# Two-sided sparse feature transform with clipping, then four dense layers

A Trainium2 kernel in raw Bass, and a series of changes to it. Each change is traced through the code, then its result is given.

The kernel scores 2048 positions in four pairs of chunks, one chunk of 512 positions per side. For 320 positions of a chunk the vector engine makes one-hot rows, the tensor engine counts them, and the scalar engine turns the counts into `multihot`; the other 192 positions are summed from `feature_rows` by accumulating gathers on gpsimd. The feature weights arrive in `stages`, are scaled by a power of two and split into a high and a low fp16 half in `split`, which has two slots indexed by `n % 2`; the tensor engine transposes each of 20 sections into `layer` banks, and the halves are copied to `weights`. The products are clipped into `hidden0` and pass through four dense layers. Semaphores alone order the engines: `high_split` and `low_split` count written halves, `high_turned` and `low_turned` count transposed ones, and `high_placed` and `low_placed` count copied ones.

## The inputs

The reference program's inputs, by name, type and shape:

~~~text
r_white_indices: int32 [2048, 30]
r_black_indices: int32 [2048, 30]
L0_rec_ft_w: float32 [512, 4476]
L0_rec_w1: float32 [512, 1024]
L0_rec_b1: float32 [512]
L0_rec_w2: float32 [256, 512]
L0_rec_b2: float32 [256]
L0_rec_w3: float32 [128, 256]
L0_rec_b3: float32 [128]
L0_rec_wo: float32 [1, 128]
L0_rec_bo: float32 [1]
~~~

## The kernel

This version passes the check below.

~~~python
import concourse.bass as bass
from concourse import mybir
from contextlib import ExitStack
SIDES = 2
ACTIVE = 30
FEATURES = 4476
HIDDEN = 512
BATCH = 2048
TILE = 128
HIGHS = -(-FEATURES // TILE)
PADDED = HIGHS * TILE
CHUNK = 512
PAIRS = BATCH // CHUNK
ROWS = 4
CHAINS = 3
GATHERED = CHAINS * TILE // SIDES
COUNTED = CHUNK - GATHERED
QUADS = COUNTED // ROWS
ALL_QUADS = SIDES * PAIRS * QUADS
INDEX_PART = (ALL_QUADS - QUADS) // 2
PAIRS_OF_INDICES = ROWS * ACTIVE
GROUP = 4
GROUPS = QUADS // GROUP
COUNTS = HIGHS * ROWS
COUNT_STRIDE = 256
UNIT_TILES = HIDDEN // TILE
SECTIONS = 5
SECTION = HIGHS // SECTIONS
SECTION_COLUMNS = SECTION * TILE
RING = 5
H1 = 512
H2 = 256
H3 = 128
MAX_FLOAT_EXPONENT_PAIR = 254
SCALED_EXPONENT = 14
def nnue_kernel(nc, indices, gather_indices, code_table, unit_matrix, ft_w, feature_rows, w1, w2, w3, biases, bo, out):
    F32, F16, I32 = mybir.dt.float32, mybir.dt.float16, mybir.dt.int32
    ALU, ACT, AX = mybir.AluOpType, mybir.ActivationFunctionType, mybir.AxisListType
    ctx = ExitStack()
    with ctx:
        def sb(name, shape, dt):
            return ctx.enter_context(nc.sbuf_tensor(name, shape, dt))
        def pb(name, shape, dt):
            return ctx.enter_context(nc.psum_tensor(name, shape, dt))
        def sem(name):
            return ctx.enter_context(nc.semaphore(name))
        weights = sb("weights", [TILE, 2, HIGHS, HIDDEN], F16)
        multihot_region = sb("multihot_region", [TILE, (HIGHS * COUNTED * (SIDES - 1) + 2 * 2 * PADDED)], F16)
        multihot = [multihot_region[:, HIGHS * COUNTED * i:HIGHS * COUNTED * (i + 1)]
                    .rearrange("p (k n) -> p k n", n=COUNTED) for i in range(SIDES)]
        mlp_region = sb("mlp_region", [TILE, 8 * H1 + 4 * H2 + 2 * H3], F32)
        hidden_region = sb("hidden_region", [TILE, H1 // TILE + SIDES * UNIT_TILES, CHUNK], F32)
        hidden1 = hidden_region[:, 0:H1 // TILE, :]
        hidden0 = hidden_region[:, H1 // TILE:, :]
        small_region = sb("small_region", [TILE, 2 * 2 * SECTION_COLUMNS], F16)
        high_hot = sb("high_hot", [PAIRS_OF_INDICES, RING, COUNTS, GROUP], F16)
        low_hot = sb("low_hot", [PAIRS_OF_INDICES, RING, TILE, GROUP], F16)
        high = sb("high", [PAIRS_OF_INDICES, ALL_QUADS], F16)
        low = sb("low", [PAIRS_OF_INDICES, ALL_QUADS], F16)
        codes = sb("codes", [PAIRS_OF_INDICES, COUNTS + TILE, GROUP], F16)
        high_codes = codes[:, 0:COUNTS, :]
        low_codes = codes[:, COUNTS:COUNTS + TILE, :]
        section_largest = sb("section_largest", [TILE, UNIT_TILES, SECTIONS], F32)
        largest = sb("largest", [TILE, UNIT_TILES], F32)
        power = sb("power", [TILE, UNIT_TILES], I32)
        unscale = sb("unscale", [TILE, UNIT_TILES], F32)
        scale = sb("scale", [TILE, UNIT_TILES], F32)
        bias = sb("bias", [TILE, 8], F32)
        bias_out = sb("bias_out", [1, 1], F32)
        listed = sb("listed", [TILE, PAIRS, CHAINS, ACTIVE], I32)
        equal = sb("equal", [TILE, CHAINS, ACTIVE, ACTIVE - 1], F16)
        repeated = sb("repeated", [TILE, CHAINS, ACTIVE], F16)
        rows_wanted = sb("rows_wanted", [TILE, CHAINS, ACTIVE], I32)
        sums = [sb(f"sums{chain}", [TILE, HIDDEN], F32) for chain in range(CHAINS)]
        unit_matrix32 = sb("unit_matrix32", [TILE, TILE], F32)
        hidden_words = hidden_region[:, :, :].rearrange("p k n -> p (k n)")
        stages = [hidden_words[:, hidden_words.shape[1] - PADDED:]]
        stages += [multihot_region[:, HIGHS * COUNTED + 2 * PADDED * i:HIGHS * COUNTED + 2 * PADDED * (i + 1)]
                   .bitcast(F32) for i in range(2)]
        stages += [mlp_region[:, 0:PADDED]]
        w1_sb = mlp_region[:, 0:8 * H1].rearrange("p (k n) -> p k n", n=H1)
        w2_sb = mlp_region[:, 8 * H1:8 * H1 + 4 * H2].rearrange("p (k n) -> p k n", n=H2)
        w3_sb = mlp_region[:, 8 * H1 + 4 * H2:].rearrange("p (k n) -> p k n", n=H3)
        index = hidden_words[0:PAIRS_OF_INDICES, 0:ALL_QUADS].bitcast(I32)
        high_int = hidden_words[0:PAIRS_OF_INDICES, ALL_QUADS:ALL_QUADS + INDEX_PART].bitcast(I32)
        identity_at = hidden_words.shape[1] - PADDED - TILE // 2
        identity = hidden_words[:, identity_at:identity_at + TILE // 2].bitcast(F16)
        assert ALL_QUADS + INDEX_PART <= identity_at and identity_at + TILE // 2 <= H1 // TILE * CHUNK
        split = small_region[:, :].rearrange("p (s h n) -> p s h n", s=2, h=2)
        hidden2 = small_region[:, 0:2 * 2 * CHUNK].bitcast(F32).rearrange("p (k n) -> p k n", n=CHUNK)
        hidden3 = small_region[:, 4 * CHUNK:6 * CHUNK].bitcast(F32)
        scores = hidden2[0:1, 0, :]
        transform_banks = pb("transform", [TILE, 2, CHUNK], F32)
        transform = transform_banks[:, :, 0:COUNTED]
        counts = pb("counts", [TILE, 2, GROUP, COUNT_STRIDE], F32)
        layer = pb("layer", [TILE, 2, CHUNK], F32)
        turned = [layer[:, i, :].bitcast(F16)[:, 0:SECTION_COLUMNS] for i in range(2)]
        index_loaded = sem("index_loaded")
        codes_loaded = sem("codes_loaded")
        identity_loaded = sem("identity_loaded")
        first_stage_loaded = [sem(f"first_stage{s}_loaded") for s in range(SECTIONS)]
        stage_loaded = [None] + [sem(f"stage{m}_loaded") for m in range(1, UNIT_TILES)]
        mlp_loaded = sem("mlp_loaded")
        bias_loaded = sem("bias_loaded")
        pad_cleared = sem("pad_cleared")
        index_steps = sem("index_steps")
        onehots_ready = sem("onehots_ready")
        counted = sem("counted")
        multihot_ready = sem("multihot_ready")
        maxima_found = sem("maxima_found")
        scale_steps = sem("scale_steps")
        listed_loaded = sem("listed_loaded")
        equal_cleared = sem("equal_cleared")
        repeat_steps = sem("repeat_steps")
        rows_ready = sem("rows_ready")
        gathered = [sem(f"gathered{chain}") for chain in range(CHAINS)]
        sums_turned = sem("sums_turned")
        sums_clipped = sem("sums_clipped")
        high_split = sem("high_split")
        low_split = sem("low_split")
        high_turned = sem("high_turned")
        low_turned = sem("low_turned")
        high_placed = sem("high_placed")
        low_placed = sem("low_placed")
        transform_done = sem("transform_done")
        transform_read = sem("transform_read")
        hidden0_ready = sem("hidden0_ready")
        layer_done = sem("layer_done")
        layer_read = sem("layer_read")
        stored = sem("stored")
        LAYER_BANKS = H1 // TILE + H2 // TILE + H3 // TILE + 1
        block = ctx.enter_context(nc.Block())
        @block.sync
        def _(sp):
            sp.dma_start(index, indices).then_inc(index_loaded, 16)
            for s in range(SECTIONS):
                columns = slice(s * SECTION_COLUMNS, min((s + 1) * SECTION_COLUMNS, FEATURES))
                sp.dma_start(stages[0][:, columns], ft_w[0:TILE, columns]).then_inc(first_stage_loaded[s], 16)
            for m in range(1, UNIT_TILES):
                sp.dma_start(stages[m][:, 0:FEATURES], ft_w[m * TILE:(m + 1) * TILE, :])\
                    .then_inc(stage_loaded[m], 16)
            sp.dma_start(listed[:, :, :, :], gather_indices).then_inc(listed_loaded, 16)
            sp.wait_ge(high_split, UNIT_TILES * SECTIONS)
            sp.wait_ge(low_split, UNIT_TILES * SECTIONS)
            sp.dma_start(w1_sb, w1).then_inc(mlp_loaded, 16)
            sp.dma_start(w2_sb, w2).then_inc(mlp_loaded, 16)
            sp.dma_start(w3_sb, w3).then_inc(mlp_loaded, 16)
            with sp.Fori(0, PAIRS) as pair:
                sp.wait_ge(layer_read, LAYER_BANKS * pair + LAYER_BANKS)
                sp.dma_start(out[0:1, bass.ds(pair * CHUNK, CHUNK)], scores).then_inc(stored, 16)
            sp.wait_ge(stored, 16 * PAIRS)
        @block.gpsimd
        def _(pool):
            for stage in stages:
                nc.gpsimd.memset(stage[:, FEATURES:PADDED], 0.0).then_inc(pad_cleared, 1)
            nc.gpsimd.memset(equal[:, :, :, :], 0.0).then_inc(equal_cleared, 1)
            nc.gpsimd.memset(unit_matrix32[:, :], 0.0).then_inc(equal_cleared, 1)
            pool.wait_ge(equal_cleared, 2)
            nc.gpsimd.affine_select(out=unit_matrix32[:, :], in_=unit_matrix32[:, :], compare_op=ALU.not_equal,
                                    fill=1.0, base=0, pattern=[[-1, TILE]], channel_multiplier=1)\
                .then_inc(equal_cleared, 1)
            with pool.Fori(0, PAIRS) as pair:
                pool.wait_ge(rows_ready, pair + 1)
                for j in range(ACTIVE):
                    for chain in range(CHAINS):
                        if j:
                            pool.wait_ge(gathered[chain], 16 * ACTIVE * pair + 16 * j)
                        pool.nop(nofuse=True)
                        nc.gpsimd.indirect_dma_start(
                            out=sums[chain][:, :], out_offset=None, in_=feature_rows,
                            in_offset=bass.IndirectOffsetOnAxis(ap=rows_wanted[:, chain, j:j + 1], axis=0),
                            compute_op=ALU.add if j else ALU.bypass).then_inc(gathered[chain], 16)
        @block.vector
        def _(dve):
            def split_indices(part, first, size):
                quads = slice(first, first + size)
                to = slice(0, size)
                nc.vector.tensor_scalar(high_int[:, to], index[:, quads], 7, None,
                                        ALU.arith_shift_right).then_inc(index_steps, 1)
                dve.wait_ge(index_steps, 3 * part + 1)
                nc.vector.tensor_copy(high[:, quads], high_int[:, to]).then_inc(index_steps, 1)
                dve.wait_ge(index_steps, 3 * part + 2)
                nc.vector.scalar_tensor_tensor(out=low[:, quads], in0=high[:, quads], scalar=-float(TILE),
                                               in1=index[:, quads], op0=ALU.mult, op1=ALU.add)\
                    .then_inc(index_steps, 1)
                dve.wait_ge(index_steps, 3 * part + 3)
            def compare(group, slot, ring_full=True):
                if ring_full:
                    dve.wait_ge(counted, group - (RING - 1))
                quads = bass.ds(group * GROUP, GROUP)
                nc.vector.tensor_tensor(
                    high_hot[:, slot, :, :], high_codes,
                    high[:, quads].unsqueeze(1).to_broadcast([PAIRS_OF_INDICES, COUNTS, GROUP]), ALU.is_equal)
                nc.vector.tensor_tensor(
                    low_hot[:, slot, :, :], low_codes,
                    low[:, quads].unsqueeze(1).to_broadcast([PAIRS_OF_INDICES, TILE, GROUP]), ALU.is_equal)\
                    .then_inc(onehots_ready, 1)
            def section_maximum(m, s):
                if m == 0:
                    dve.wait_ge(first_stage_loaded[s], 16)
                else:
                    dve.wait_ge(stage_loaded[m], 16)
                dve.wait_ge(pad_cleared, m + 1)
                nc.vector.tensor_reduce(section_largest[:, m, s:s + 1],
                                        stages[m][:, s * SECTION_COLUMNS:(s + 1) * SECTION_COLUMNS], AX.X,
                                        ALU.max, apply_absolute_value=True).then_inc(maxima_found, 1)
            def weight_scale(m):
                dve.wait_ge(maxima_found, SECTIONS * (m + 1))
                column = slice(m, m + 1)
                nc.vector.tensor_reduce(largest[:, column], section_largest[:, m, :], AX.X, ALU.max)\
                    .then_inc(scale_steps, 1)
                dve.wait_ge(scale_steps, 4 * m + 1)
                nc.vector.tensor_scalar(power[:, column], largest[:, column].bitcast(I32), 0xFF << 23, None,
                                        ALU.bitwise_and).then_inc(scale_steps, 1)
                dve.wait_ge(scale_steps, 4 * m + 2)
                nc.vector.tensor_scalar(unscale[:, column].bitcast(I32), power[:, column],
                                        float((SCALED_EXPONENT + 1) << 23), float(SCALED_EXPONENT << 23),
                                        ALU.max, ALU.subtract).then_inc(scale_steps, 1)
                dve.wait_ge(scale_steps, 4 * m + 3)
                nc.vector.tensor_scalar(scale[:, column].bitcast(I32), unscale[:, column].bitcast(I32),
                                        -1.0, float(MAX_FLOAT_EXPONENT_PAIR << 23),
                                        ALU.mult, ALU.add).then_inc(scale_steps, 1)
                dve.wait_ge(scale_steps, 4 * m + 4)
            def split_low(n):
                m, s = divmod(n, SECTIONS)
                dve.wait_ge(high_split, n + 1)
                if n >= 2:
                    dve.wait_ge(low_turned, n - 1)
                nc.vector.scalar_tensor_tensor(
                    out=split[:, n % 2, 1, :], in0=stages[m][:, s * SECTION_COLUMNS:(s + 1) * SECTION_COLUMNS],
                    scalar=scale[:, m:m + 1], in1=split[:, n % 2, 0, :],
                    op0=ALU.mult, op1=ALU.subtract).then_inc(low_split, 1)
            def place_low(n):
                m, s = divmod(n, SECTIONS)
                dve.wait_ge(low_turned, n + 1)
                nc.vector.tensor_copy(weights[:, 1, s * SECTION:(s + 1) * SECTION, m * TILE:(m + 1) * TILE],
                                      turned[1].rearrange("p (k n) -> p k n", n=TILE))\
                    .then_inc(low_placed, 1)
            def find_rows(pair):
                for d in range(1, ACTIVE):
                    last = nc.vector.tensor_tensor(
                        equal[:, :, d:ACTIVE, d - 1], listed[:, bass.ds(pair, 1), :, d:ACTIVE].squeeze(1),
                        listed[:, bass.ds(pair, 1), :, 0:ACTIVE - d].squeeze(1), ALU.is_equal)
                last.then_inc(repeat_steps, 1)
                dve.wait_ge(repeat_steps, 2 * pair + 1)
                nc.vector.tensor_reduce(repeated[:, :, :], equal[:, :, :, :], AX.X, ALU.max)\
                    .then_inc(repeat_steps, 1)
                dve.wait_ge(repeat_steps, 2 * pair + 2)
                nc.vector.scalar_tensor_tensor(
                    out=rows_wanted[:, :, :], in0=repeated[:, :, :], scalar=float(FEATURES),
                    in1=listed[:, bass.ds(pair, 1), :, :].squeeze(1), op0=ALU.mult, op1=ALU.max)\
                    .then_inc(rows_ready, 1)
            def clip_sums(pair):
                for chain in range(CHAINS):
                    dve.wait_ge(sums_turned, CHAINS * pair + chain + 1)
                    if chain < SIDES:
                        to = hidden0[:, UNIT_TILES * chain:UNIT_TILES * (chain + 1), COUNTED:COUNTED + TILE]
                        units = layer[:, chain, :].rearrange("p (m n) -> p m n", n=TILE)
                    else:
                        to = hidden0[:, :, COUNTED + TILE:CHUNK].rearrange("p (s m) n -> p s m n", s=SIDES)
                        units = transform_banks[:, 0, :].rearrange("p (m s n) -> p s m n", s=SIDES, m=UNIT_TILES)
                    nc.vector.tensor_scalar(to, units, 1.0, -1.0, ALU.min, ALU.max).then_inc(sums_clipped, 1)
            def clip(unit_tile, bank, row, m):
                dve.wait_ge(transform_done, unit_tile + 1)
                nc.vector.tensor_scalar(hidden0[:, row, 0:COUNTED], transform[:, bank, :],
                                        unscale[:, bass.ds(m, 1)], 1.0, ALU.mult, ALU.min)\
                    .then_inc(transform_read, 1)
                dve.wait_ge(transform_read, unit_tile + 1)
                nc.vector.tensor_scalar(hidden0[:, row, 0:COUNTED], hidden0[:, row, 0:COUNTED], -1.0, None, ALU.max)\
                    .then_inc(hidden0_ready, 1)
            dve.wait_ge(index_loaded, 16)
            split_indices(0, 0, QUADS)
            dve.wait_ge(codes_loaded, 16)
            for g in range(EARLY_GROUPS):
                compare(g, g % RING, g >= RING)
                for section in EARLY_MAXIMA.get(g, ()):
                    section_maximum(0, section)
            weight_scale(0)
            for g in extra_groups():
                compare(g, g % RING)
            split_low(0)
            for s in range(SECTIONS):
                if s + 1 < SECTIONS:
                    split_low(s + 1)
                for g in second_groups(s):
                    compare(g, g % RING)
                if s > 0:
                    place_low(s - 1)
            for s in range(SECTIONS):
                for g in third_groups(s):
                    compare(g, g % RING)
                section_maximum(1, s)
                if s == LAST_PLACED_AT:
                    place_low(SECTIONS - 1)
            weight_scale(1)
            split_low(SECTIONS)
            dve.wait_ge(listed_loaded, 16)
            dve.wait_ge(equal_cleared, 1)
            for g in first_chunk_groups(0):
                compare(GROUPS + g, g % RING)
            for n in range(UNIT_TILES * SECTIONS):
                m, s = divmod(n, SECTIONS)
                if n == ROWS_AT:
                    find_rows(0)
                for section in LATER_MAXIMA.get(n, ()):
                    section_maximum(*section)
                    if section[1] == SECTIONS - 1:
                        weight_scale(section[0])
                for t in turned_after(n):
                    if t + 1 < UNIT_TILES * SECTIONS:
                        split_low(t + 1)
                if n + 1 < UNIT_TILES * SECTIONS:
                    for g in first_chunk_groups(n + 1):
                        compare(GROUPS + g, g % RING)
                for t in turned_after(n):
                    place_low(t)
                if n == SECTIONS - 1:
                    split_indices(1, QUADS, INDEX_PART)
                    split_indices(2, QUADS + INDEX_PART, INDEX_PART)
                if s == SECTIONS - 1:
                    clip(m, m % 2, m, m)
            def products_of(chunk, side):
                with dve.Fori(0, UNIT_TILES // 2) as half:
                    for parity in range(2):
                        m = 2 * half + parity
                        for j in range(TILE_GROUPS * parity, TILE_GROUPS * (parity + 1)):
                            compare(GROUPS * chunk + GROUPS + 2 * TILE_GROUPS * half + j, j % RING)
                        clip(UNIT_TILES * chunk + m, parity, UNIT_TILES * side + m, m)
            with dve.Fori(0, PAIRS - 1) as pair:
                products_of(2 * pair + 1, 1)
                clip_sums(pair)
                find_rows(pair + 1)
                products_of(2 * pair + 2, 0)
            for m in range(UNIT_TILES):
                clip(UNIT_TILES * (2 * PAIRS - 1) + m, m % 2, UNIT_TILES + m, m)
            clip_sums(PAIRS - 1)
        @block.scalar
        def _(act):
            act.dma_start(codes[:, :, :], code_table).then_inc(codes_loaded, 16)
            act.dma_start(identity, unit_matrix).then_inc(identity_loaded, 16)
            act.dma_start(bias[:, :], biases).then_inc(bias_loaded, 16)
            act.dma_start(bias_out[:, :], bo).then_inc(bias_loaded, 16)
            def place_multihot(group, bank, quad_columns, side):
                act.wait_ge(counted, group + 1)
                nc.scalar.activation(
                    multihot[side][:, :, quad_columns].rearrange("p h (q b) -> p h q b", b=ROWS),
                    counts[:, bank, :, 0:COUNTS].rearrange("p q (h b) -> p h q b", b=ROWS),
                    ACT.Sign).then_inc(multihot_ready, 1)
            def split_high(n):
                m, s = divmod(n, SECTIONS)
                if s == 0:
                    act.wait_ge(scale_steps, 4 * m + 4)
                if n >= 2:
                    act.wait_ge(low_split, n - 1)
                    act.wait_ge(high_turned, n - 1)
                columns = slice(s * SECTION_COLUMNS, (s + 1) * SECTION_COLUMNS)
                nc.scalar.activation(split[:, n % 2, 0, :], stages[m][:, columns], ACT.Copy,
                                     scale=scale[:, m:m + 1]).then_inc(high_split, 1)
            def place_high(n):
                m, s = divmod(n, SECTIONS)
                act.wait_ge(high_turned, n + 1)
                nc.scalar.activation(weights[:, 0, s * SECTION:(s + 1) * SECTION, m * TILE:(m + 1) * TILE],
                                     turned[0].rearrange("p (k n) -> p k n", n=TILE), ACT.Copy)\
                    .then_inc(high_placed, 1)
            def columns_of(g):
                return slice(g * GROUP * ROWS, (g + 1) * GROUP * ROWS)
            def columns_at(g):
                return bass.ds(g * (GROUP * ROWS), GROUP * ROWS)
            for g in range(EARLY_GROUPS):
                place_multihot(g, g % 2, columns_of(g), 0)
            split_high(0)
            split_high(1)
            for s in range(SECTIONS):
                place_high(s)
                if s + 2 < SECTIONS:
                    split_high(s + 2)
                for g in second_groups(s):
                    place_multihot(g, g % 2, columns_of(g), 0)
            for s in range(SECTIONS):
                for g in third_groups(s):
                    place_multihot(g, g % 2, columns_of(g), 0)
            split_high(SECTIONS)
            split_high(SECTIONS + 1)
            for n in range(UNIT_TILES * SECTIONS):
                groups = first_chunk_groups(n)
                if groups and groups[0] == 0:
                    act.wait_ge(low_split, 3 * SECTIONS)
                for g in groups:
                    place_multihot(GROUPS + g, g % 2, columns_of(g), 1)
                for t in turned_after(n):
                    place_high(t)
                    if t + 2 < UNIT_TILES * SECTIONS:
                        split_high(t + 2)
            def place_groups(first_group, side):
                with act.Fori(0, UNIT_TILES // 2) as half:
                    for j in range(2 * TILE_GROUPS):
                        g = 2 * TILE_GROUPS * half + j
                        place_multihot(first_group + g, j % 2, columns_at(g), side)
            def relu_bank(pair, bank_number, to):
                act.wait_ge(layer_done, LAYER_BANKS * pair + bank_number + 1)
                nc.scalar.activation(to, layer[:, bank_number % 2, :], ACT.Relu,
                                     bias=bias[:, bank_number:bank_number + 1]).then_inc(layer_read, 1)
            def relu_layers(pair):
                for t in range(H1 // TILE):
                    relu_bank(pair, t, hidden1[:, t, :])
                for t in range(H2 // TILE):
                    relu_bank(pair, 4 + t, hidden2[:, t, :])
                relu_bank(pair, 6, hidden3)
            def score(pair):
                act.wait_ge(layer_done, LAYER_BANKS * pair + LAYER_BANKS)
                nc.scalar.activation(scores, layer[0:1, 1, :], ACT.Identity, bias=bias_out[:, :])\
                    .then_inc(layer_read, 1)
            act.wait_ge(bias_loaded, 32)
            with act.Fori(0, PAIRS - 1) as pair:
                place_groups(GROUPS * (2 * pair + 2), 0)
                relu_layers(pair)
                place_groups(GROUPS * (2 * pair + 3), 1)
                score(pair)
                act.wait_ge(stored, 16 * pair + 16)
            relu_layers(PAIRS - 1)
            score(PAIRS - 1)
        @block.tensor
        def _(pe):
            def count(group, slot, bank, first=False):
                pe.wait_ge(onehots_ready, group + 1)
                if not first:
                    pe.wait_ge(multihot_ready, group - 1)
                for q in range(GROUP):
                    last = nc.tensor.matmul(counts[:, bank, q, 0:COUNTS], low_hot[:, slot, :, q],
                                            high_hot[:, slot, :, q], start=True, stop=True)
                last.then_inc(counted, 1)
            def turn(n):
                for part, was_placed, was_turned in ((0, high_placed, high_turned), (1, low_placed, low_turned)):
                    if part == 0:
                        pe.wait_ge(high_split, n + 1)
                    else:
                        pe.wait_ge(low_split, n + 1)
                    if n:
                        pe.wait_ge(was_placed, n)
                    for k in range(SECTION):
                        last = nc.tensor.transpose(turned[part][:, k * TILE:(k + 1) * TILE],
                                                   split[:, n % 2, part, k * TILE:(k + 1) * TILE],
                                                   identity)
                    last.then_inc(was_turned, 1)
            def multiply(side, units, bank, s, positions=slice(0, COUNTED), between=()):
                between = list(between)
                for k in range(s * SECTION, (s + 1) * SECTION):
                    for part in range(2):
                        last = nc.tensor.matmul(transform[:, bank, positions], weights[:, part, k, units],
                                                multihot[side][:, k, positions],
                                                start=(k == 0 and part == 0),
                                                stop=(k == HIGHS - 1 and part == 1))
                    if between and (k - s * SECTION) % 2 == 1:
                        count(*between.pop(0))
                for group in between:
                    count(*group)
                return last
            for g in range(EARLY_GROUPS):
                count(g, g % RING, g % 2, first=g < 2)
            pe.wait_ge(identity_loaded, 16)
            first_half = slice(0, COUNTED // 2)
            second_half = slice(COUNTED // 2, COUNTED)
            def multiply_first_half(s):
                if s == 0:
                    pe.wait_ge(multihot_ready, GROUPS // 2)
                pe.wait_ge(high_placed, s + 1)
                pe.wait_ge(low_placed, s + 1)
                multiply(0, slice(0, TILE), 0, s, first_half, [(g, g % RING, g % 2) for g in third_groups(s)])
            for s in range(SECTIONS):
                turn(s)
                for g in second_groups(s):
                    count(g, g % RING, g % 2)
                if s >= SECTIONS - HALF_FROM:
                    multiply_first_half(s - (SECTIONS - HALF_FROM))
            for s in range(HALF_FROM, SECTIONS):
                multiply_first_half(s)
            pe.wait_ge(multihot_ready, GROUPS)
            for n in range(UNIT_TILES * SECTIONS):
                m, s = divmod(n, SECTIONS)
                if m >= 2 and s == 0:
                    pe.wait_ge(transform_read, m - 1)
                if m > 0:
                    pe.wait_ge(high_placed, n + 1)
                    pe.wait_ge(low_placed, n + 1)
                last = multiply(0, slice(m * TILE, (m + 1) * TILE), m % 2, s,
                                slice(0, COUNTED) if m > 0 else second_half,
                                [(GROUPS + g, g % RING, g % 2) for g in first_chunk_groups(n)])
                if s == SECTIONS - 1:
                    last.then_inc(transform_done, 1)
                for t in turned_after(n):
                    turn(t)
            def multiply_chunk(chunk, side):
                with pe.Fori(0, UNIT_TILES // 2) as half:
                    pe.wait_ge(multihot_ready, GROUPS * chunk + GROUPS)
                    for parity in range(2):
                        m = 2 * half + parity
                        pe.wait_ge(transform_read, UNIT_TILES * chunk + m - 1)
                        counts_made = 0
                        for s in range(SECTIONS):
                            last = multiply(side, bass.ds(m * TILE, TILE), parity, s)
                            if s == SECTIONS - 1:
                                last.then_inc(transform_done, 1)
                            while counts_made < TILE_GROUPS * (s + 1) // SECTIONS:
                                j = TILE_GROUPS * parity + counts_made
                                count(GROUPS * chunk + GROUPS + 2 * TILE_GROUPS * half + j, j % RING, j % 2)
                                counts_made += 1
            def dense(pair, bank_number, weight, activation, inputs_ready, before):
                tiles = len(weight)
                pe.wait_ge(inputs_ready, before)
                for k in range(tiles):
                    if k == tiles - 1:
                        pe.wait_ge(inputs_ready, before + 1)
                    last = nc.tensor.matmul(layer[:, bank_number % 2, :], weight[k], activation[:, k, :],
                                            start=(k == 0), stop=(k == tiles - 1))
                last.then_inc(layer_done, 1)
            def turn_sums(pair):
                for chain in range(CHAINS):
                    pe.wait_ge(gathered[chain], 16 * ACTIVE * pair + 16 * ACTIVE)
                    if chain == 2:
                        pe.wait_ge(transform_read, SIDES * UNIT_TILES * (pair + 1) - 1)
                    bank = layer[:, chain, :] if chain < 2 else transform_banks[:, 0, :]
                    for m in range(UNIT_TILES):
                        last = nc.tensor.transpose(bank[:, m * TILE:(m + 1) * TILE],
                                                   sums[chain][:, m * TILE:(m + 1) * TILE], unit_matrix32[:, :])
                    last.then_inc(sums_turned, 1)
            def later_layers(pair):
                banks = LAYER_BANKS * pair
                pe.wait_ge(sums_clipped, CHAINS * pair + CHAINS)
                for t in range(H1 // TILE):
                    if t >= 2:
                        pe.wait_ge(layer_read, banks + t - 1)
                    dense(pair, t, [w1_sb[:, k, t * TILE:(t + 1) * TILE] for k in range(SIDES * UNIT_TILES)],
                          hidden0, hidden0_ready, SIDES * UNIT_TILES * pair + 7)
                for t in range(H2 // TILE):
                    if t == 1:
                        pe.wait_ge(layer_read, banks + 4)
                    dense(pair, 4 + t, [w2_sb[:, k, t * TILE:(t + 1) * TILE] for k in range(H1 // TILE)],
                          hidden1, layer_read, banks + 3)
                dense(pair, 6, [w3_sb[:, k, :] for k in range(H2 // TILE)], hidden2, layer_read, banks + 5)
            def output_layer(pair):
                pe.wait_ge(layer_read, LAYER_BANKS * pair + 7)
                nc.tensor.matmul(layer[0:1, 1, :], bias[:, 7:8], hidden3, start=True, stop=True)\
                    .then_inc(layer_done, 1)
            pe.wait_ge(mlp_loaded, 48)
            pe.wait_ge(equal_cleared, 3)
            pe.wait_ge(bias_loaded, 32)
            with pe.Fori(0, PAIRS - 1) as pair:
                multiply_chunk(2 * pair + 1, 1)
                turn_sums(pair)
                later_layers(pair)
                multiply_chunk(2 * pair + 2, 0)
                output_layer(pair)
            pe.wait_ge(layer_read, LAYER_BANKS * (PAIRS - 1))
            pe.wait_ge(multihot_ready, GROUPS * SIDES * PAIRS)
            for m in range(UNIT_TILES):
                pe.wait_ge(transform_read, UNIT_TILES * (SIDES * PAIRS - 1) + m - 1)
                for s in range(SECTIONS):
                    last = multiply(1, slice(m * TILE, (m + 1) * TILE), m % 2, s)
                last.then_inc(transform_done, 1)
            turn_sums(PAIRS - 1)
            later_layers(PAIRS - 1)
            output_layer(PAIRS - 1)
TILE_GROUPS = GROUPS // UNIT_TILES
assert 2 * TILE_GROUPS % RING == 0
EARLY_GROUPS = 8
LATE_GROUPS = EARLY_GROUPS + 2 * SECTIONS
EARLY_MAXIMA = {3: (0, 1), 4: (2,), 5: (3, 4)}
LATER_MAXIMA = {n: ((2 + n // SECTIONS, n % SECTIONS),) for n in range(2 * SECTIONS)}
ROWS_AT = 0
LAST_PLACED_AT = 3
def extra_groups():
    return ()
def second_groups(s):
    return range(EARLY_GROUPS + 2 * s, EARLY_GROUPS + 2 * s + 2)
def third_groups(s):
    if s < HALF_FROM:
        return range(0)
    rest, steps, s = GROUPS - LATE_GROUPS, SECTIONS - HALF_FROM, s - HALF_FROM
    return range(LATE_GROUPS + rest * s // steps, LATE_GROUPS + rest * (s + 1) // steps)
HALF_FROM = 3
def turned_after(n):
    def through(n):
        return max(SECTIONS, min(UNIT_TILES * SECTIONS, n + 3 + (n >= 7) + (n >= 9)))
    return range(through(n - 1), through(n))
def first_chunk_groups(n):
    first, last = 11, UNIT_TILES * SECTIONS
    if n < first:
        return range(0)
    return range(GROUPS * (n - first) // (last - first), GROUPS * (n - first + 1) // (last - first))
def kernel(**inputs):
    import numpy as np
    import concourse.bacc as bacc
    from concourse.bass_utils import run_bass_kernel_spmd
    def counted(name):
        a = np.asarray(inputs[name]).reshape(PAIRS, CHUNK, ACTIVE)[:, :COUNTED]
        a = a.reshape(PAIRS, QUADS, ROWS, ACTIVE)
        return a.transpose(2, 3, 0, 1).reshape(PAIRS_OF_INDICES, PAIRS, QUADS)
    def gathered(name):
        return np.asarray(inputs[name]).reshape(PAIRS, CHUNK, ACTIVE)[:, COUNTED:].transpose(1, 0, 2)
    white, black = gathered("r_white_indices"), gathered("r_black_indices")
    chains = [white[:TILE], black[:TILE], np.concatenate([white[TILE:], black[TILE:]])]
    def both(side):
        return np.ascontiguousarray(np.stack([side("r_white_indices"), side("r_black_indices")], axis=2))
    def tiled(name):
        a = np.asarray(inputs["L0_rec_" + name]).T
        return np.ascontiguousarray(a.reshape(-1, TILE, a.shape[1]).transpose(1, 0, 2))
    def columns(name):
        return np.asarray(inputs["L0_rec_" + name]).reshape(-1, TILE).T
    owner = np.arange(PAIRS_OF_INDICES)[:, None, None] // ACTIVE
    high_codes = np.where(np.arange(ROWS)[None, None, :] == owner, np.arange(HIGHS)[None, :, None], -1)
    low_codes = np.broadcast_to(np.arange(TILE), (PAIRS_OF_INDICES, TILE))
    codes = np.concatenate([high_codes.reshape(PAIRS_OF_INDICES, COUNTS), low_codes], axis=1)
    arrays = {
        "indices": both(counted).reshape(PAIRS_OF_INDICES, ALL_QUADS),
        "gather_indices": np.ascontiguousarray(np.stack(chains, axis=2)),
        "codes": np.repeat(codes[:, :, None], GROUP, axis=2).astype(np.float16),
        "identity": np.eye(TILE, dtype=np.float16),
        "ft_w": np.ascontiguousarray(inputs["L0_rec_ft_w"]),
        "feature_rows": np.pad(np.asarray(inputs["L0_rec_ft_w"]).T, ((0, 1), (0, 0))),
        "w1": tiled("w1"), "w2": tiled("w2"), "w3": tiled("w3"),
        "biases": np.ascontiguousarray(np.concatenate(
            [columns("b1"), columns("b2"), columns("b3"), columns("wo")], axis=1)),
        "bo": np.asarray(inputs["L0_rec_bo"]).reshape(1, 1),
    }
    nc = bacc.Bacc("TRN2", target_bir_lowering=False, num_devices=1)
    args = {name: nc.dram_tensor(f"{name}_dram", a.shape, mybir.dt.from_np(a.dtype), kind="ExternalInput").ap()
            for name, a in arrays.items()}
    out = nc.dram_tensor("scores_dram", (1, BATCH), mybir.dt.float32, kind="ExternalOutput").ap()
    nnue_kernel(nc, *args.values(), out)
    result = run_bass_kernel_spmd(nc, [{f"{name}_dram": a for name, a in arrays.items()}], core_ids=[0])
    return result.results[0]["scores_dram"].reshape(BATCH)
~~~

## The check

Each version is built for the chip and then run in the instruction-level simulator with its race detector on. The run must end, and the outputs must be finite and agree with the reference within bounds. A version can fail by a data race (a PSUM bank conflict among them), a semaphore race, a deadlock, NaN or inf, wrong values, a read of memory that it has not written, or a refusal by the build. The simulator fills memory that was never written with NaN and refuses most reads of bytes that still belong to an earlier tile.

## Change 1, to the kernel above

~~~diff
--- before.py
+++ after.py
@@ -118,6 +118,8 @@
         sums_clipped = sem("sums_clipped")
         high_split = sem("high_split")
         low_split = sem("low_split")
+        pool_split = sem("pool_split")
+        section_scaled = sem("section_scaled")
         high_turned = sem("high_turned")
         low_turned = sem("low_turned")
         high_placed = sem("high_placed")
@@ -129,6 +131,11 @@
         layer_read = sem("layer_read")
         stored = sem("stored")
         LAYER_BANKS = H1 // TILE + H2 // TILE + H3 // TILE + 1
+        def wait_low_split(engine, n):
+            if n > 0:
+                engine.wait_ge(low_split, vector_splits(n))
+            if n in POOL_SECTIONS:
+                engine.wait_ge(pool_split, POOL_SECTIONS.index(n) + 1)
         block = ctx.enter_context(nc.Block())
         @block.sync
         def _(sp):
@@ -141,7 +148,7 @@
                     .then_inc(stage_loaded[m], 16)
             sp.dma_start(listed[:, :, :, :], gather_indices).then_inc(listed_loaded, 16)
             sp.wait_ge(high_split, UNIT_TILES * SECTIONS)
-            sp.wait_ge(low_split, UNIT_TILES * SECTIONS)
+            wait_low_split(sp, UNIT_TILES * SECTIONS - 1)
             sp.dma_start(w1_sb, w1).then_inc(mlp_loaded, 16)
             sp.dma_start(w2_sb, w2).then_inc(mlp_loaded, 16)
             sp.dma_start(w3_sb, w3).then_inc(mlp_loaded, 16)
@@ -159,6 +166,17 @@
             nc.gpsimd.affine_select(out=unit_matrix32[:, :], in_=unit_matrix32[:, :], compare_op=ALU.not_equal,
                                     fill=1.0, base=0, pattern=[[-1, TILE]], channel_multiplier=1)\
                 .then_inc(equal_cleared, 1)
+            for i, n in enumerate(POOL_SECTIONS):
+                m, s = divmod(n, SECTIONS)
+                section = stages[m][:, s * SECTION_COLUMNS:(s + 1) * SECTION_COLUMNS]
+                pool.wait_ge(high_split, n + 1)
+                nc.gpsimd.tensor_scalar(section, section, scale[:, m:m + 1], 1.0, ALU.mult, ALU.mult)\
+                    .then_inc(section_scaled, 1)
+                pool.wait_ge(section_scaled, i + 1)
+                if n >= 2:
+                    pool.wait_ge(low_turned, n - 1)
+                nc.gpsimd.tensor_tensor(split[:, n % 2, 1, :], section, split[:, n % 2, 0, :],
+                                        ALU.subtract).then_inc(pool_split, 1)
             with pool.Fori(0, PAIRS) as pair:
                 pool.wait_ge(rows_ready, pair + 1)
                 for j in range(ACTIVE):
@@ -223,6 +241,8 @@
                 dve.wait_ge(scale_steps, 4 * m + 4)
             def split_low(n):
                 m, s = divmod(n, SECTIONS)
+                if n in POOL_SECTIONS:
+                    return
                 dve.wait_ge(high_split, n + 1)
                 if n >= 2:
                     dve.wait_ge(low_turned, n - 1)
@@ -351,7 +371,7 @@
                 if s == 0:
                     act.wait_ge(scale_steps, 4 * m + 4)
                 if n >= 2:
-                    act.wait_ge(low_split, n - 1)
+                    wait_low_split(act, n - 2)
                     act.wait_ge(high_turned, n - 1)
                 columns = slice(s * SECTION_COLUMNS, (s + 1) * SECTION_COLUMNS)
                 nc.scalar.activation(split[:, n % 2, 0, :], stages[m][:, columns], ACT.Copy,
@@ -384,7 +404,7 @@
             for n in range(UNIT_TILES * SECTIONS):
                 groups = first_chunk_groups(n)
                 if groups and groups[0] == 0:
-                    act.wait_ge(low_split, 3 * SECTIONS)
+                    wait_low_split(act, 3 * SECTIONS - 1)
                 for g in groups:
                     place_multihot(GROUPS + g, g % 2, columns_of(g), 1)
                 for t in turned_after(n):
@@ -434,7 +454,7 @@
                     if part == 0:
                         pe.wait_ge(high_split, n + 1)
                     else:
-                        pe.wait_ge(low_split, n + 1)
+                        wait_low_split(pe, n)
                     if n:
                         pe.wait_ge(was_placed, n)
                     for k in range(SECTION):
@@ -564,6 +584,9 @@
 assert 2 * TILE_GROUPS % RING == 0
 EARLY_GROUPS = 8
 LATE_GROUPS = EARLY_GROUPS + 2 * SECTIONS
+POOL_SECTIONS = (2, 4, 6)
+def vector_splits(n):
+    return n + 1 - sum(p <= n for p in POOL_SECTIONS)
 EARLY_MAXIMA = {3: (0, 1), 4: (2,), 5: (3, 4)}
 LATER_MAXIMA = {n: ((2 + n // SECTIONS, n % SECTIONS),) for n in range(2 * SECTIONS)}
 ROWS_AT = 0
~~~

The change moves the low-half split of sections 2, 4 and 6 from `split_low` to gpsimd, which scales `stages[m]` in place, signals on `pool_split`, and has readers wait through `wait_low_split`. Two things are to be checked: whether every section's low half is complete before `turn` transposes it, and whether section 6 of `stages[1]` has been read for the last time before `multihot[1]` overwrites it.

`wait_low_split` waits on `low_split` only `if n > 0`, and on `pool_split` only for members of `POOL_SECTIONS = (2, 4, 6)`. Section 0 is neither, so `wait_low_split(pe, 0)` emits nothing. `split_low(0)` on the vector engine still writes `split[:, 0, 1, :]`, released by `high_split` at 1. `turn(0)` needs only that same count for its seven high transposes; its seven low ones follow with no wait, since `if n:` is false too. Those reads of `small_region` are unordered against the write.

`wait_low_split(act, 0)` is empty as well, so `split_high(2)` can overwrite `split[:, 0, 0, :]` under `split_low(0)`. That is met later, because `place_high(0)` stands before it on the scalar queue.

`multihot[1]` starts at the bytes of `stages[1]` and is first written at `n == 11`. `split_high(8)`, issued at `n == 4`, waits for `pool_split` at 3, posted by the subtraction of section 6. The Trainium skill, "PSUM — Partial Sum Buffer", calls ScalarE's queue strict FIFO, so this overwrite is ordered. Section 0's low half is not.

Verdict: it fails with a data race.

Result: the version failed with a data race.

~~~text
RaceCondition: Single-core race (core 0)
READ(small_region) without proper synchronization with prior op WRITE(small_region) which is DVE instruction #29, but this READ is only synchronized with DVE instructions through #28.
Prior Instruction I-683 : DVE TensorScalarPtr wait:S[high_split]>=1 out=[dt.float16@small_region_set+896:[[3584, 128], [1, 896]]] in=[dt.float32@hidden_region_set+1664:[[6144, 128], [1, 896]], dt.float32@scale_set:[[4, 128], [1, 1]], dt.float16@small_region_set:[[3584, 128], [1, 896]]] op0=AluOpType.mult reverse0=False op1=AluOpType.subtract reverse1=False apply_transpose=False is_tensor_scalar_addr=False is_scalar_tensor_tensor=True is_tensor_tensor_scan=False negate_second_output=False  update:S[low_split]++1
[cut]
~~~

## Change 2, to the kernel above

~~~diff
--- before.py
+++ after.py
@@ -118,6 +118,8 @@
         sums_clipped = sem("sums_clipped")
         high_split = sem("high_split")
         low_split = sem("low_split")
+        pool_split = sem("pool_split")
+        section_scaled = sem("section_scaled")
         high_turned = sem("high_turned")
         low_turned = sem("low_turned")
         high_placed = sem("high_placed")
@@ -129,6 +131,11 @@
         layer_read = sem("layer_read")
         stored = sem("stored")
         LAYER_BANKS = H1 // TILE + H2 // TILE + H3 // TILE + 1
+        def wait_low_split(engine, n):
+            if n > 0:
+                engine.wait_ge(low_split, vector_splits(n))
+            if n in POOL_SECTIONS:
+                engine.wait_ge(pool_split, POOL_SECTIONS.index(n) + 1)
         block = ctx.enter_context(nc.Block())
         @block.sync
         def _(sp):
@@ -141,7 +148,7 @@
                     .then_inc(stage_loaded[m], 16)
             sp.dma_start(listed[:, :, :, :], gather_indices).then_inc(listed_loaded, 16)
             sp.wait_ge(high_split, UNIT_TILES * SECTIONS)
-            sp.wait_ge(low_split, UNIT_TILES * SECTIONS)
+            wait_low_split(sp, UNIT_TILES * SECTIONS - 1)
             sp.dma_start(w1_sb, w1).then_inc(mlp_loaded, 16)
             sp.dma_start(w2_sb, w2).then_inc(mlp_loaded, 16)
             sp.dma_start(w3_sb, w3).then_inc(mlp_loaded, 16)
@@ -159,6 +166,17 @@
             nc.gpsimd.affine_select(out=unit_matrix32[:, :], in_=unit_matrix32[:, :], compare_op=ALU.not_equal,
                                     fill=1.0, base=0, pattern=[[-1, TILE]], channel_multiplier=1)\
                 .then_inc(equal_cleared, 1)
+            for i, n in enumerate(POOL_SECTIONS):
+                m, s = divmod(n, SECTIONS)
+                section = stages[m][:, s * SECTION_COLUMNS:(s + 1) * SECTION_COLUMNS]
+                pool.wait_ge(high_split, n + 1)
+                nc.gpsimd.tensor_scalar(section, section, scale[:, m:m + 1], 1.0, ALU.mult, ALU.mult)\
+                    .then_inc(section_scaled, 1)
+                pool.wait_ge(section_scaled, i + 1)
+                if n >= 2:
+                    pool.wait_ge(low_turned, n - 1)
+                nc.gpsimd.tensor_tensor(split[:, n % 2, 1, :], section, split[:, n % 2, 0, :],
+                                        ALU.subtract).then_inc(pool_split, 1)
             with pool.Fori(0, PAIRS) as pair:
                 pool.wait_ge(rows_ready, pair + 1)
                 for j in range(ACTIVE):
@@ -223,6 +241,8 @@
                 dve.wait_ge(scale_steps, 4 * m + 4)
             def split_low(n):
                 m, s = divmod(n, SECTIONS)
+                if n in POOL_SECTIONS:
+                    return
                 dve.wait_ge(high_split, n + 1)
                 if n >= 2:
                     dve.wait_ge(low_turned, n - 1)
@@ -351,7 +371,7 @@
                 if s == 0:
                     act.wait_ge(scale_steps, 4 * m + 4)
                 if n >= 2:
-                    act.wait_ge(low_split, n - 1)
+                    wait_low_split(act, n - 2)
                     act.wait_ge(high_turned, n - 1)
                 columns = slice(s * SECTION_COLUMNS, (s + 1) * SECTION_COLUMNS)
                 nc.scalar.activation(split[:, n % 2, 0, :], stages[m][:, columns], ACT.Copy,
@@ -384,7 +404,7 @@
             for n in range(UNIT_TILES * SECTIONS):
                 groups = first_chunk_groups(n)
                 if groups and groups[0] == 0:
-                    act.wait_ge(low_split, 3 * SECTIONS)
+                    wait_low_split(act, 3 * SECTIONS - 1)
                 for g in groups:
                     place_multihot(GROUPS + g, g % 2, columns_of(g), 1)
                 for t in turned_after(n):
@@ -434,7 +454,7 @@
                     if part == 0:
                         pe.wait_ge(high_split, n + 1)
                     else:
-                        pe.wait_ge(low_split, n + 1)
+                        wait_low_split(pe, n)
                     if n:
                         pe.wait_ge(was_placed, n)
                     for k in range(SECTION):
@@ -564,6 +584,9 @@
 assert 2 * TILE_GROUPS % RING == 0
 EARLY_GROUPS = 8
 LATE_GROUPS = EARLY_GROUPS + 2 * SECTIONS
+POOL_SECTIONS = (2, 4)
+def vector_splits(n):
+    return n + 1 - sum(p <= n for p in POOL_SECTIONS)
 EARLY_MAXIMA = {3: (0, 1), 4: (2,), 5: (3, 4)}
 LATER_MAXIMA = {n: ((2 + n // SECTIONS, n % SECTIONS),) for n in range(2 * SECTIONS)}
 ROWS_AT = 0
~~~

The change hands the low-half split of sections 2 and 4 to gpsimd, counted on `pool_split`, and replaces direct `low_split` waits with `wait_low_split`. Two things are to be checked: whether gpsimd scales a section of `stages[0]` in place only after all other readers of the unscaled values, and whether `wait_low_split` orders `turn` and `split_high` behind the low split of each section, whichever engine made it.

Sections 2 and 4 of `stages[0]` are read unscaled by `section_maximum(0, s)` and by `split_high`; `split_low` returns before its own read. `weight_scale(0)` waits for five `maxima_found`, `split_high(0)` for `scale_steps` at 4, and gpsimd for `high_split` at 3 for section 2 and at 5 for section 4. Both readers are therefore finished when the in-place `tensor_scalar` starts.

For sections 1 to 4 `vector_splits` gives 2, 2, 3 and 3, with `pool_split` at 1 and 2 for sections 2 and 4, which matches the vector engine's order 0, 1, 3. Section 0 fails `if n > 0` and is not in `(2, 4)`, so `wait_low_split(pe, 0)` emits no wait. One `high_split` releases both `split_low(0)`, which writes `split[:, 0, 1, :]`, and `turn(0)`, whose low transposes directly follow its seven high ones. They read `small_region` unordered against that write.

`split_high(2)` also loses its `low_split` wait and can overwrite `split[:, 0, 0, :]` while `split_low(0)` reads it. It comes after `place_high(0)`, so the transposes meet the race first.

Verdict: it fails with a data race.

Result: the version failed with a data race.

~~~text
RaceCondition: Single-core race (core 0)
READ(small_region) without proper synchronization with prior op WRITE(small_region) which is DVE instruction #29, but this READ is only synchronized with DVE instructions through #28.
Prior Instruction I-678 : DVE TensorScalarPtr wait:S[high_split]>=1 out=[dt.float16@small_region_set+896:[[3584, 128], [1, 896]]] in=[dt.float32@hidden_region_set+1664:[[6144, 128], [1, 896]], dt.float32@scale_set:[[4, 128], [1, 1]], dt.float16@small_region_set:[[3584, 128], [1, 896]]] op0=AluOpType.mult reverse0=False op1=AluOpType.subtract reverse1=False apply_transpose=False is_tensor_scalar_addr=False is_scalar_tensor_tensor=True is_tensor_tensor_scan=False negate_second_output=False  update:S[low_split]++1
[cut]
~~~

## Change 3, to the kernel above

~~~diff
--- before.py
+++ after.py
@@ -118,6 +118,8 @@
         sums_clipped = sem("sums_clipped")
         high_split = sem("high_split")
         low_split = sem("low_split")
+        pool_split = sem("pool_split")
+        section_scaled = sem("section_scaled")
         high_turned = sem("high_turned")
         low_turned = sem("low_turned")
         high_placed = sem("high_placed")
@@ -129,6 +131,11 @@
         layer_read = sem("layer_read")
         stored = sem("stored")
         LAYER_BANKS = H1 // TILE + H2 // TILE + H3 // TILE + 1
+        def wait_low_split(engine, n):
+            if n > 0:
+                engine.wait_ge(low_split, vector_splits(n))
+            if n in POOL_SECTIONS:
+                engine.wait_ge(pool_split, POOL_SECTIONS.index(n) + 1)
         block = ctx.enter_context(nc.Block())
         @block.sync
         def _(sp):
@@ -141,7 +148,7 @@
                     .then_inc(stage_loaded[m], 16)
             sp.dma_start(listed[:, :, :, :], gather_indices).then_inc(listed_loaded, 16)
             sp.wait_ge(high_split, UNIT_TILES * SECTIONS)
-            sp.wait_ge(low_split, UNIT_TILES * SECTIONS)
+            wait_low_split(sp, UNIT_TILES * SECTIONS - 1)
             sp.dma_start(w1_sb, w1).then_inc(mlp_loaded, 16)
             sp.dma_start(w2_sb, w2).then_inc(mlp_loaded, 16)
             sp.dma_start(w3_sb, w3).then_inc(mlp_loaded, 16)
@@ -159,6 +166,17 @@
             nc.gpsimd.affine_select(out=unit_matrix32[:, :], in_=unit_matrix32[:, :], compare_op=ALU.not_equal,
                                     fill=1.0, base=0, pattern=[[-1, TILE]], channel_multiplier=1)\
                 .then_inc(equal_cleared, 1)
+            for i, n in enumerate(POOL_SECTIONS):
+                m, s = divmod(n, SECTIONS)
+                section = stages[m][:, s * SECTION_COLUMNS:(s + 1) * SECTION_COLUMNS]
+                pool.wait_ge(high_split, n + 1)
+                nc.gpsimd.tensor_scalar(section, section, scale[:, m:m + 1], 1.0, ALU.mult, ALU.mult)\
+                    .then_inc(section_scaled, 1)
+                pool.wait_ge(section_scaled, i + 1)
+                if n >= 2:
+                    pool.wait_ge(low_turned, n - 1)
+                nc.gpsimd.tensor_tensor(split[:, n % 2, 1, :], section, split[:, n % 2, 0, :],
+                                        ALU.subtract).then_inc(pool_split, 1)
             with pool.Fori(0, PAIRS) as pair:
                 pool.wait_ge(rows_ready, pair + 1)
                 for j in range(ACTIVE):
@@ -223,6 +241,8 @@
                 dve.wait_ge(scale_steps, 4 * m + 4)
             def split_low(n):
                 m, s = divmod(n, SECTIONS)
+                if n in POOL_SECTIONS:
+                    return
                 dve.wait_ge(high_split, n + 1)
                 if n >= 2:
                     dve.wait_ge(low_turned, n - 1)
@@ -351,7 +371,7 @@
                 if s == 0:
                     act.wait_ge(scale_steps, 4 * m + 4)
                 if n >= 2:
-                    act.wait_ge(low_split, n - 1)
+                    wait_low_split(act, n - 2)
                     act.wait_ge(high_turned, n - 1)
                 columns = slice(s * SECTION_COLUMNS, (s + 1) * SECTION_COLUMNS)
                 nc.scalar.activation(split[:, n % 2, 0, :], stages[m][:, columns], ACT.Copy,
@@ -384,7 +404,7 @@
             for n in range(UNIT_TILES * SECTIONS):
                 groups = first_chunk_groups(n)
                 if groups and groups[0] == 0:
-                    act.wait_ge(low_split, 3 * SECTIONS)
+                    wait_low_split(act, 3 * SECTIONS - 1)
                 for g in groups:
                     place_multihot(GROUPS + g, g % 2, columns_of(g), 1)
                 for t in turned_after(n):
@@ -564,6 +584,9 @@
 assert 2 * TILE_GROUPS % RING == 0
 EARLY_GROUPS = 8
 LATE_GROUPS = EARLY_GROUPS + 2 * SECTIONS
+POOL_SECTIONS = (0, 2, 4, 6)
+def vector_splits(n):
+    return n + 1 - sum(p <= n for p in POOL_SECTIONS)
 EARLY_MAXIMA = {3: (0, 1), 4: (2,), 5: (3, 4)}
 LATER_MAXIMA = {n: ((2 + n // SECTIONS, n % SECTIONS),) for n in range(2 * SECTIONS)}
 ROWS_AT = 0
~~~

The change moves the low-half split of sections 0, 2, 4 and 6 to gpsimd, with `wait_low_split` on the scalar and sync engines, while `turn` keeps its `low_split` wait. Two things are to be checked: whether `turn` waits on counts that are reachable and cover the section it transposes, and whether gpsimd overwrites `split[:, n % 2, 1, :]` only after its previous contents are transposed.

`turn(n)` waits for `low_split` at `n + 1` and never for `pool_split`. With `POOL_SECTIONS = (0, 2, 4, 6)`, the vector engine's first post on `low_split` is `split_low(1)`, which needs only `high_split` at 2. That post satisfies `turn(0)`, whose low transposes read `split[:, 0, 1, :]`. The writer of that half is gpsimd's subtraction for section 0, which posts `pool_split` alone. No line puts the transposes behind it, so the read of `small_region` races with the gpsimd write.

A second fault lies one section on. `turn(1)` wants `low_split` at 2, and the second post is `split_low(3)`. That waits for `low_turned` at 2, which `turn(1)` itself posts: a closed circle. `turn(0)` precedes `turn(1)` on the tensor queue, so the race is met first.

Before its subtraction gpsimd waits for `low_turned` at 1, 3 and 5 for sections 2, 4 and 6. Those counts are `turn(0)`, `turn(2)` and `turn(4)`, the previous users of slot 0, and section 0 has no predecessor. This side is ordered; the read in `turn(0)` is not.

Verdict: it fails with a data race.

Result: the version failed with a data race.

~~~text
RaceCondition: Single-core race (core 0)
READ(small_region) without proper synchronization with prior op WRITE(small_region) which is Pool instruction #14, but this READ is only synchronized with Pool instructions through #5.
Prior Instruction I-100 :  PL TensorTensor wait:S[section_scaled]>=1 out=[dt.float16@small_region_set+896:[[3584, 128], [1, 896]]] in=[dt.float32@hidden_region_set+1664:[[6144, 128], [1, 896]], dt.float16@small_region_set:[[3584, 128], [1, 896]]] op=AluOpType.subtract  update:S[pool_split]++1
[cut]
~~~

## Change 4, to the kernel above

~~~diff
--- before.py
+++ after.py
@@ -118,6 +118,8 @@
         sums_clipped = sem("sums_clipped")
         high_split = sem("high_split")
         low_split = sem("low_split")
+        pool_split = sem("pool_split")
+        section_scaled = sem("section_scaled")
         high_turned = sem("high_turned")
         low_turned = sem("low_turned")
         high_placed = sem("high_placed")
@@ -129,6 +131,11 @@
         layer_read = sem("layer_read")
         stored = sem("stored")
         LAYER_BANKS = H1 // TILE + H2 // TILE + H3 // TILE + 1
+        def wait_low_split(engine, n):
+            if n > 0:
+                engine.wait_ge(low_split, vector_splits(n))
+            if n in POOL_SECTIONS:
+                engine.wait_ge(pool_split, POOL_SECTIONS.index(n) + 1)
         block = ctx.enter_context(nc.Block())
         @block.sync
         def _(sp):
@@ -141,7 +148,7 @@
                     .then_inc(stage_loaded[m], 16)
             sp.dma_start(listed[:, :, :, :], gather_indices).then_inc(listed_loaded, 16)
             sp.wait_ge(high_split, UNIT_TILES * SECTIONS)
-            sp.wait_ge(low_split, UNIT_TILES * SECTIONS)
+            wait_low_split(sp, UNIT_TILES * SECTIONS - 1)
             sp.dma_start(w1_sb, w1).then_inc(mlp_loaded, 16)
             sp.dma_start(w2_sb, w2).then_inc(mlp_loaded, 16)
             sp.dma_start(w3_sb, w3).then_inc(mlp_loaded, 16)
@@ -159,6 +166,17 @@
             nc.gpsimd.affine_select(out=unit_matrix32[:, :], in_=unit_matrix32[:, :], compare_op=ALU.not_equal,
                                     fill=1.0, base=0, pattern=[[-1, TILE]], channel_multiplier=1)\
                 .then_inc(equal_cleared, 1)
+            for i, n in enumerate(POOL_SECTIONS):
+                m, s = divmod(n, SECTIONS)
+                section = stages[m][:, s * SECTION_COLUMNS:(s + 1) * SECTION_COLUMNS]
+                pool.wait_ge(high_split, n + 1)
+                nc.gpsimd.tensor_scalar(section, section, scale[:, m:m + 1], 1.0, ALU.mult, ALU.mult)\
+                    .then_inc(section_scaled, 1)
+                pool.wait_ge(section_scaled, i + 1)
+                if n >= 2:
+                    pool.wait_ge(low_turned, n - 1)
+                nc.gpsimd.tensor_tensor(split[:, n % 2, 1, :], section, split[:, n % 2, 0, :],
+                                        ALU.subtract).then_inc(pool_split, 1)
             with pool.Fori(0, PAIRS) as pair:
                 pool.wait_ge(rows_ready, pair + 1)
                 for j in range(ACTIVE):
@@ -223,6 +241,8 @@
                 dve.wait_ge(scale_steps, 4 * m + 4)
             def split_low(n):
                 m, s = divmod(n, SECTIONS)
+                if n in POOL_SECTIONS:
+                    return
                 dve.wait_ge(high_split, n + 1)
                 if n >= 2:
                     dve.wait_ge(low_turned, n - 1)
@@ -237,6 +257,9 @@
                                       turned[1].rearrange("p (k n) -> p k n", n=TILE))\
                     .then_inc(low_placed, 1)
             def find_rows(pair):
+                if isinstance(pair, int):
+                    dve.wait_ge(listed_loaded, 16)
+                    dve.wait_ge(equal_cleared, 1)
                 for d in range(1, ACTIVE):
                     last = nc.vector.tensor_tensor(
                         equal[:, :, d:ACTIVE, d - 1], listed[:, bass.ds(pair, 1), :, d:ACTIVE].squeeze(1),
@@ -280,6 +303,8 @@
                 compare(g, g % RING)
             split_low(0)
             for s in range(SECTIONS):
+                if ROWS_AT == s - 20:
+                    find_rows(0)
                 if s + 1 < SECTIONS:
                     split_low(s + 1)
                 for g in second_groups(s):
@@ -294,8 +319,6 @@
                     place_low(SECTIONS - 1)
             weight_scale(1)
             split_low(SECTIONS)
-            dve.wait_ge(listed_loaded, 16)
-            dve.wait_ge(equal_cleared, 1)
             for g in first_chunk_groups(0):
                 compare(GROUPS + g, g % RING)
             for n in range(UNIT_TILES * SECTIONS):
@@ -351,7 +374,7 @@
                 if s == 0:
                     act.wait_ge(scale_steps, 4 * m + 4)
                 if n >= 2:
-                    act.wait_ge(low_split, n - 1)
+                    wait_low_split(act, n - 2)
                     act.wait_ge(high_turned, n - 1)
                 columns = slice(s * SECTION_COLUMNS, (s + 1) * SECTION_COLUMNS)
                 nc.scalar.activation(split[:, n % 2, 0, :], stages[m][:, columns], ACT.Copy,
@@ -384,7 +407,7 @@
             for n in range(UNIT_TILES * SECTIONS):
                 groups = first_chunk_groups(n)
                 if groups and groups[0] == 0:
-                    act.wait_ge(low_split, 3 * SECTIONS)
+                    wait_low_split(act, 3 * SECTIONS - 1)
                 for g in groups:
                     place_multihot(GROUPS + g, g % 2, columns_of(g), 1)
                 for t in turned_after(n):
@@ -434,7 +457,7 @@
                     if part == 0:
                         pe.wait_ge(high_split, n + 1)
                     else:
-                        pe.wait_ge(low_split, n + 1)
+                        wait_low_split(pe, n)
                     if n:
                         pe.wait_ge(was_placed, n)
                     for k in range(SECTION):
@@ -564,9 +587,12 @@
 assert 2 * TILE_GROUPS % RING == 0
 EARLY_GROUPS = 8
 LATE_GROUPS = EARLY_GROUPS + 2 * SECTIONS
+POOL_SECTIONS = (0, 2, 4)
+def vector_splits(n):
+    return n + 1 - sum(p <= n for p in POOL_SECTIONS)
 EARLY_MAXIMA = {3: (0, 1), 4: (2,), 5: (3, 4)}
 LATER_MAXIMA = {n: ((2 + n // SECTIONS, n % SECTIONS),) for n in range(2 * SECTIONS)}
-ROWS_AT = 0
+ROWS_AT = -18
 LAST_PLACED_AT = 3
 def extra_groups():
     return ()
~~~

The change moves the low-half split of sections 0, 2 and 4 to gpsimd and calls `find_rows(0)` earlier, inside the first section loop, with its own waits. Two things are to be checked: whether `wait_low_split` covers every section for `turn` and `split_high`, and whether `find_rows(0)` runs exactly once, after `listed` is loaded and `equal` cleared, without blocking work it depends on.

The vector engine posts `low_split` for section 1, section 3 and every section from 5 to 19, 17 posts in all. `vector_splits` gives 1 at section 1, 2 at section 3 and `n - 2` from section 5, ending at 17. Sections 0, 2 and 4 ask `pool_split` for 1, 2 and 3, posted by gpsimd in that order. The `if n > 0` test drops only section 0's vector count, and `vector_splits(0)` is 0. `turn(n)` passes `n`; `split_high(n)` passes `n - 2`, the section whose subtraction last read the half being overwritten. Every section is covered.

`ROWS_AT` is -18, so `ROWS_AT == s - 20` holds at `s == 2` only, and `n == ROWS_AT` never holds for 0 to 19. `find_rows(0)` is issued once. Its `listed_loaded` comes from a DMA issued ahead of the sync queue's first wait, and `equal_cleared` at 1 from a memset ahead of gpsimd's first wait. Neither needs the vector engine, so the stop ends. The three `find_rows(pair + 1)` calls follow on the same queue, behind those waits.

Verdict: it passes the check.

Result: the version passed the check.

## Change 5, on top of change 4

~~~diff
--- before.py
+++ after.py
@@ -257,9 +257,6 @@
                                       turned[1].rearrange("p (k n) -> p k n", n=TILE))\
                     .then_inc(low_placed, 1)
             def find_rows(pair):
-                if isinstance(pair, int):
-                    dve.wait_ge(listed_loaded, 16)
-                    dve.wait_ge(equal_cleared, 1)
                 for d in range(1, ACTIVE):
                     last = nc.vector.tensor_tensor(
                         equal[:, :, d:ACTIVE, d - 1], listed[:, bass.ds(pair, 1), :, d:ACTIVE].squeeze(1),
@@ -303,8 +300,6 @@
                 compare(g, g % RING)
             split_low(0)
             for s in range(SECTIONS):
-                if ROWS_AT == s - 20:
-                    find_rows(0)
                 if s + 1 < SECTIONS:
                     split_low(s + 1)
                 for g in second_groups(s):
@@ -319,6 +314,8 @@
                     place_low(SECTIONS - 1)
             weight_scale(1)
             split_low(SECTIONS)
+            dve.wait_ge(listed_loaded, 16)
+            dve.wait_ge(equal_cleared, 1)
             for g in first_chunk_groups(0):
                 compare(GROUPS + g, g % RING)
             for n in range(UNIT_TILES * SECTIONS):
@@ -592,7 +589,7 @@
     return n + 1 - sum(p <= n for p in POOL_SECTIONS)
 EARLY_MAXIMA = {3: (0, 1), 4: (2,), 5: (3, 4)}
 LATER_MAXIMA = {n: ((2 + n // SECTIONS, n % SECTIONS),) for n in range(2 * SECTIONS)}
-ROWS_AT = -18
+ROWS_AT = 0
 LAST_PLACED_AT = 3
 def extra_groups():
     return ()
~~~

The change returns `find_rows(0)` and its `listed_loaded` and `equal_cleared` waits to their later places, with gpsimd still splitting sections 0, 2 and 4. Two things are to be checked: whether `find_rows(0)` is issued exactly once, behind both waits, so `rows_ready` releases the gathers, and whether the `low_split` and `pool_split` thresholds in `wait_low_split` cover each section's low half.

`ROWS_AT` is 0 and the call in the first section loop is gone, leaving `if n == ROWS_AT` in the loop over twenty sections, true at `n == 0` alone. The lines `dve.wait_ge(listed_loaded, 16)` and `dve.wait_ge(equal_cleared, 1)` stand before that loop on the same queue. The call raises `rows_ready` to 1, which gpsimd's first trip awaits. gpsimd arrives there after three splits whose last waits on other engines are `high_split` at 5 and `low_turned` at 3; sections 0 to 4 supply both without any gathered row. The gathers are released, and three `find_rows(pair + 1)` calls bring the count to 4.

gpsimd posts `pool_split` 1, 2 and 3 for sections 0, 2 and 4. Vector posts 1, 2, 3 and 4 belong to sections 1, 3, 5 and 6, exactly the values of `vector_splits` there, and post 17 belongs to section 19. Section 0 skips `low_split` but waits for `pool_split` at 1. Both writers of a low half wait for `low_turned` at `n - 1` before reusing slot `n % 2`. Each low half is written before it is read and read before it is rewritten.

Verdict: it passes the check.

Result: the version passed the check.

## Change 6, on top of change 5

~~~diff
--- before.py
+++ after.py
@@ -454,7 +454,7 @@
                     if part == 0:
                         pe.wait_ge(high_split, n + 1)
                     else:
-                        wait_low_split(pe, n)
+                        pe.wait_ge(low_split, n + 1)
                     if n:
                         pe.wait_ge(was_placed, n)
                     for k in range(SECTION):
@@ -584,7 +584,7 @@
 assert 2 * TILE_GROUPS % RING == 0
 EARLY_GROUPS = 8
 LATE_GROUPS = EARLY_GROUPS + 2 * SECTIONS
-POOL_SECTIONS = (0, 2, 4)
+POOL_SECTIONS = (2, 4)
 def vector_splits(n):
     return n + 1 - sum(p <= n for p in POOL_SECTIONS)
 EARLY_MAXIMA = {3: (0, 1), 4: (2,), 5: (3, 4)}
~~~

The change returns section 0 to the vector engine, leaving gpsimd sections 2 and 4, and makes `turn` wait on `low_split` at `n + 1`. Two things are to be checked: whether `split_high(2)` overwrites `split[:, 0, 0, :]` only after `split_low(0)` has read it, and whether `low_split` can reach each threshold in `turn` and implies that section's low half is written.

`split_high(2)` writes `split[:, 0, 0, :]`, which `split_low(0)` reads on the vector engine. Its guard is `wait_low_split(act, 0)`: `if n > 0` is false and 0 is not in `POOL_SECTIONS = (2, 4)`, so no wait is emitted. What remains is `high_turned` at 1, posted by the seven high transposes of `turn(0)`, which need only `high_split` at 1. `split_low(0)` starts on that same count and reports on `low_split`, which the scalar engine does not consult here. The overwrite of `small_region` is unordered against the read, and a late `split_low(0)` would subtract section 2's high half.

In `turn`, thresholds 1 and 2 are posts of `split_low(0)` and `split_low(1)`. Threshold 3 comes from `split_low(3)`, so `turn(2)` can read section 2 before gpsimd wrote it. Threshold 4 needs `split_low(5)`, but the vector engine first stops in `place_low(3)` for `low_turned` at 4, which only `turn(3)` posts: a circle. Both lie behind `high_split` at 3, which `split_high(2)` itself posts, so the overwrite is met first.

Verdict: it fails with a data race.

Result: the version failed with a data race.

~~~text
RaceCondition: Single-core race (core 0)
WRITE(small_region) without proper synchronization with prior op READ(small_region) which is DVE instruction #29, but this WRITE is only synchronized with DVE instructions through #28.
Prior Instruction I-678 : DVE TensorScalarPtr wait:S[high_split]>=1 out=[dt.float16@small_region_set+896:[[3584, 128], [1, 896]]] in=[dt.float32@hidden_region_set+1664:[[6144, 128], [1, 896]], dt.float32@scale_set:[[4, 128], [1, 1]], dt.float16@small_region_set:[[3584, 128], [1, 896]]] op0=AluOpType.mult reverse0=False op1=AluOpType.subtract reverse1=False apply_transpose=False is_tensor_scalar_addr=False is_scalar_tensor_tensor=True is_tensor_tensor_scan=False negate_second_output=False  update:S[low_split]++1
[cut]
~~~

## Change 7, on top of change 5

~~~diff
--- before.py
+++ after.py
@@ -371,7 +371,7 @@
                 if s == 0:
                     act.wait_ge(scale_steps, 4 * m + 4)
                 if n >= 2:
-                    wait_low_split(act, n - 2)
+                    act.wait_ge(low_split, n - 1)
                     act.wait_ge(high_turned, n - 1)
                 columns = slice(s * SECTION_COLUMNS, (s + 1) * SECTION_COLUMNS)
                 nc.scalar.activation(split[:, n % 2, 0, :], stages[m][:, columns], ACT.Copy,
~~~

The change makes `split_high` wait for `low_split` at `n - 1` in place of `wait_low_split(act, n - 2)`, with gpsimd still splitting sections 0, 2 and 4. Two things are to be checked: whether `low_split` can reach each threshold before the `split_high` that waits on it, and whether gpsimd has finished reading `split[:, n % 2, 0, :]` before `split_high` overwrites it.

With gpsimd splitting sections 0, 2 and 4, the vector engine's first two posts on `low_split` are `split_low(1)` and `split_low(3)`. `split_high(2)` wants 1, and `split_low(1)` supplies it after `high_split` at 2. `split_high(3)` wants 2, which only `split_low(3)` can supply, and that waits for `high_split` at 4, the very post of `split_high(3)`. The scalar and vector engines would wait for each other there.

`split_high(2)` overwrites `split[:, 0, 0, :]`. gpsimd's `tensor_tensor` for section 0 reads that half and reports on `pool_split`. The scalar engine waits for `low_split` at 1, which speaks of section 1 in the other slot, and for `high_turned` at 1, posted by the high transposes of `turn(0)` before that function reaches its own `pool_split` wait. Neither event follows the gpsimd subtraction, so the write to `small_region` races with its read.

`split_high(2)` stands before `split_high(3)` on the scalar queue, so the race is met before the circle can close.

Verdict: it fails with a data race.

Result: the version failed with a data race.

~~~text
RaceCondition: Single-core race (core 0)
WRITE(small_region) without proper synchronization with prior op READ(small_region) which is Pool instruction #14, but this WRITE is only synchronized with Pool instructions through #5.
Prior Instruction I-100 :  PL TensorTensor wait:S[section_scaled]>=1 out=[dt.float16@small_region_set+896:[[3584, 128], [1, 896]]] in=[dt.float32@hidden_region_set+1664:[[6144, 128], [1, 896]], dt.float16@small_region_set:[[3584, 128], [1, 896]]] op=AluOpType.subtract  update:S[pool_split]++1
Current Instruction I-1701 : ACT Activation wait:S[high_turned]>=1 out=[dt.float16@small_region_set:[[3584, 128], [1, 896]]] in=[dt.float32@hidden_region_set+3456:[[6144, 128], [1, 896]], 0, dt.float32@scale_set:[[4, 128], [1, 1]], 0] func=ActivationFunctionType.Copy  update:S[high_split]++1
~~~
